# A change to a kernel

A Trainium2 kernel in Tile. Each change is traced through the code before it is run; then its result is given, and at the end why.

## The inputs

From the reference program:

~~~python
kernel_name = 'mk_decoder_preln_d2_seqx_r8_9a8519'
~~~

The reference program's inputs, by name, type and shape:

~~~text
x: float32 [16, 256, 128]
ctx_1024: float32 [16, 64, 128]
L0_attn_Wq: float32 [128, 1024]
L0_attn_Wk: float32 [128, 1024]
L0_attn_Wv: float32 [128, 1024]
L0_attn_Wo: float32 [1024, 128]
L0_attn_bo: float32 [128]
L0_xattn_W_lin: float32 [256, 128]
L0_xattn_b_lin: float32 [128]
L0_xattn_W_gate: float32 [256, 128]
L0_xattn_b_gate: float32 [128]
L0_ffn_ln_gamma: float32 [128]
L0_ffn_ln_beta: float32 [128]
L0_ffn_router_w: float32 [128, 8]
L0_ffn_gate_up_w: float32 [8, 128, 1024]
L0_ffn_down_w: float32 [8, 512, 128]
L0_ffn_shared_gate_up_w: float32 [128, 256]
L0_ffn_shared_down_w: float32 [128, 128]
L1_attn_qkv_w: float32 [384, 128]
L1_attn_qkv_b: float32 [384]
L1_attn_out_w: float32 [128, 128]
L1_attn_out_b: float32 [128]
L1_xattn_w_q: float32 [128, 128]
L1_xattn_w_kv: float32 [256, 128]
L1_xattn_w_out: float32 [128, 128]
L1_xattn_b_out: float32 [128]
L1_ffn_gate_w: float32 [128, 8]
L1_ffn_wg: float32 [8, 128, 64]
L1_ffn_wu: float32 [8, 128, 64]
L1_ffn_wd: float32 [8, 64, 128]
L1_ffn_sg: float32 [128, 128]
L1_ffn_su: float32 [128, 128]
L1_ffn_sd: float32 [128, 128]
~~~

## The kernel

This version passes the check below. Parts that the changes do not touch are left out, as marked.

~~~python
import math
from contextlib import ExitStack
import concourse.bass as bass
import concourse.tile as tile
from concourse import mybir
from concourse.masks import make_identity
from concourse._compat import with_exitstack
F32 = mybir.dt.float32
I32 = mybir.dt.int32
AF = mybir.ActivationFunctionType
ALU = mybir.AluOpType
AX = mybir.AxisListType
PSUM = bass.MemoryType.PSUM
P = 128
B, N, D = 16, 256, 128
S = 64
T = B * N
CH = 512
NCHUNK = T // CH
TPC = CH // P
H = 16
E = 8
LN_EPS = 1e-5
BIG = 1e30
def pipelined(units, stages, lags, background=()):
    background = list(background)
    n = len(units)
    for i in range(n + max(lags)):
        for stage, lag in zip(stages, lags):
            if 0 <= i - lag < n:
                stage(units[i - lag])
        if background:
            background.pop(0)()
    for piece in background:
        piece()
@with_exitstack
def kernel_body(ctx: ExitStack, tc: tile.TileContext, a: dict, out: bass.AP):
    nc = tc.nc
    const = ctx.enter_context(tc.tile_pool(name="const", bufs=1))
    resid = ctx.enter_context(tc.tile_pool(name="resid", bufs=1))
    work = ctx.enter_context(tc.tile_pool(name="work", bufs=2))
    small = ctx.enter_context(tc.tile_pool(name="small", bufs=4))
# ... lines 43 to 49 left out
    for c in range(NCHUNK):
        x.append(
            load(
                resid,
                [P, TPC, D],
                x_rows[c * CH : (c + 1) * CH, :].rearrange("(t p) d -> p t d", p=P),
# ... lines 56 to 58 left out
    ident = const.tile([P, P], F32, tag="ident", name="ident")
    make_identity(nc, ident)
    ones = const.tile([P, CH], F32, tag="ones", name="ones")
    nc.vector.memset(ones, 1.0)
    nhalf = const.tile([P, TPC], F32, tag="nhalf", name="nhalf")
    nc.vector.memset(nhalf, -0.5)
    phalf = const.tile([P, TPC], F32, tag="phalf", name="phalf")
    nc.vector.memset(phalf, 0.5)
    def layernorm_stats(src, tag):
        st = small.tile([P, TPC, 6], F32, tag="ln_st", name=f"st_{tag}")
        mv = small.tile([P, TPC, 2], F32, tag="ln_mv", name=f"mv_{tag}")
        for t in range(TPC):
            nc.vector.bn_stats(st[:, t, :], src[:, t, :])
        for t in range(TPC):
            nc.vector.bn_aggr(mv[:, t, :], st[:, t, :])
        ve = small.tile([P, TPC], F32, tag="ln_ve", name=f"ve_{tag}")
        nc.gpsimd.tensor_scalar(ve, mv[:, :, 1], LN_EPS, None, ALU.add)
        rstd = small.tile([P, TPC], F32, tag="ln_rstd", name=f"rstd_{tag}")
        nc.gpsimd.tensor_tensor(rstd, ve, nhalf, ALU.pow)
        return mv, rstd
    def normalise(dst, src, tag):
        mv, rstd = layernorm_stats(src, tag)
        for t in range(TPC):
            nc.vector.tensor_scalar(
                dst[:, t, :], src[:, t, :], mv[:, t, 0:1], rstd[:, t : t + 1],
                ALU.subtract, ALU.mult,
            )
    def transposed(psum_pool, ptag, src, tag):
        ps = psum_pool.tile([P, CH], F32, tag=ptag, name=f"tp_{tag}")
        for t in range(TPC):
            nc.tensor.transpose(ps[:, t * P : (t + 1) * P], src[:, t, :], ident)
        return ps
    def normed_T(dst, psum_pool, ptag, c, tag, xn=None):
        if xn is None:
            xn = work.tile([P, TPC, D], F32, tag="xn", name=f"xn_{tag}")
        normalise(xn, x[c], tag)
        nc.scalar.copy(dst, transposed(psum_pool, ptag, xn, tag))
    with ExitStack() as ph:
        DH = 64
        NPAIR = H // 2
        wpool = ph.enter_context(tc.tile_pool(name="w_a0", bufs=1))
        wq = load(wpool, [P, H * DH], a["L0_attn_Wq"], "wq", nc.scalar)
        wk = load(wpool, [P, H * DH], a["L0_attn_Wk"], "wk", nc.scalar)
        wv = load(wpool, [P, H * DH], a["L0_attn_Wv"], "wv", nc.scalar)
        wo = load(
            wpool, [P, NPAIR, D], a["L0_attn_Wo"].rearrange("(c p) d -> p c d", p=P), "wo",
            nc.scalar,
        )
        bo = load(wpool, [1, D], a["L0_attn_bo"].rearrange("(o d) -> o d", o=1), "bo", nc.scalar)
        strip = wpool.tile([P, H, 2 * P], F32, tag="strip", name="strip0")
        disti = wpool.tile([P, 2 * P], I32, tag="disti", name="disti0")
        nc.gpsimd.iota(disti, [[-1, 2 * P]], base=P, channel_multiplier=1)
        dist = wpool.tile([P, 2 * P], F32, tag="dist", name="dist0")
        nc.vector.tensor_copy(dist, disti)
        base = (2.0**8) ** (1.0 / H)
        for h in range(H):
            nc.vector.tensor_scalar(
                strip[:, h, :], dist, -1.0 / base ** (h + 1), None, ALU.mult
            )
            nc.gpsimd.affine_select(
                strip[:, h, :], strip[:, h, :], [[-1, 2 * P]], ALU.is_ge, BIG,
                base=P, channel_multiplier=1,
            )
# ... lines 122 to 140 stand in the diff
                    qkvp.tile([P, NPAIR, N], F32, tag="k", name=f"k0_{b}"),
                    qkvp.tile([P, 2, H * DH], F32, tag="v", name=f"v0_{b}"),
# ... lines 143 to 247 stand in the diff
                    nc.tensor.matmul(
# ... lines 249 to 291 stand in the diff
    ctx_nat = load(
        wpool, [P, B // 2, D],
        a["ctx_1024"].rearrange("b s d -> (b s) d").rearrange("(c p) d -> p c d", p=P),
        "ctx_nat",
    )
    wcat = wpool.tile([P, 2, 2, D], F32, tag="wcat", name="wcat")
    nc.sync.dma_start(wcat[:, :, 0, :], a["L0_xattn_W_lin"].rearrange("(k p) d -> p k d", p=P))
    nc.sync.dma_start(wcat[:, :, 1, :], a["L0_xattn_W_gate"].rearrange("(k p) d -> p k d", p=P))
    bcat = wpool.tile([1, 2, D], F32, tag="bcat", name="bcat")
    nc.sync.dma_start(bcat[:, 0, :], a["L0_xattn_b_lin"].rearrange("(o d) -> o d", o=1))
    nc.sync.dma_start(bcat[:, 1, :], a["L0_xattn_b_gate"].rearrange("(o d) -> o d", o=1))
    F0 = 512
    NF0 = F0 // P
    gam = load(wpool, [P, 1], a["L0_ffn_ln_gamma"].rearrange("(d o) -> d o", o=1), "gam")
    bet = load(wpool, [P, 1], a["L0_ffn_ln_beta"].rearrange("(d o) -> d o", o=1), "bet")
    rw0 = load(wpool, [P, E], a["L0_ffn_router_w"], "rw0")
    gu0 = load(w0pool, [P, E, 2 * F0], a["L0_ffn_gate_up_w"].rearrange("e d f -> d e f"), "gu0")
    dn0 = load(
        w0pool, [P, E * NF0, D],
        a["L0_ffn_down_w"].rearrange("e f d -> (e f) d").rearrange("(c p) d -> p c d", p=P),
        "dn0",
    )
    sgu0 = load(w0pool, [P, 2 * P], a["L0_ffn_shared_gate_up_w"], "sgu0")
    sdn0 = load(wpool, [P, D], a["L0_ffn_shared_down_w"], "sdn0")
    wqk1 = load(wpool, [P, 2, 4, P], a["L1_attn_wqk"], "wqk1", nc.scalar)
    wv1 = load(wpool, [P, D], a["L1_attn_wv"], "wv1", nc.scalar)
    bqk1 = load(
        wpool, [P, 8], a["L1_attn_bqk"].rearrange("o w g p -> p (o w g)"), "bqk1", nc.scalar
    )
    bv1 = load(wpool, [1, D], a["L1_attn_bv"], "bv1", nc.scalar)
    wo1 = wpool.tile([P, D], F32, tag="wo1", name="wo1")
    for s4 in range(4):
        for g in range(4):
            at, h = (s4 * 4 + g) * 8, 4 * g + (g + s4) % 4
            nc.sync.dma_start(wo1[at : at + 8, :], a["L1_attn_wo"][h * 8 : h * 8 + 8, :])
    bo1 = load(wpool, [1, D], a["L1_attn_out_b"].rearrange("(o d) -> o d", o=1), "bo1", nc.scalar)
# ... lines 328 to 346 left out
    for e in range(E):
        nc.vector.tensor_scalar(
            sel0[:, e, :], ones[0:E, 0:P], ident[0:E, e : e + 1], None, ALU.mult
        )
        nc.vector.tensor_scalar(
            sel1[:, e // 2, e % 2, :], ones[0:E, 0:I1], ident[0:E, e : e + 1], None, ALU.mult
# ... lines 353 to 357 left out
    ctxT = wpool.tile([P, B * S], F32, tag="ctxT", name="ctxT")
    with ExitStack() as ph:
        hold = ph.enter_context(tc.tile_pool(name="hold_x0", bufs=1))
# ... lines 361 to 365 left out
        for half in range(2):
            pc = ps_t.tile([P, 4, P], F32, tag="t", name=f"ctxT_{half}")
            for c in range(4):
                nc.tensor.transpose(pc[:, c, :], ctx_nat[:, half * 4 + c, :], ident)
            nc.vector.tensor_copy(
                ctxT[:, half * 512 : (half + 1) * 512].rearrange("p (c t) -> p c t", c=4), pc
            )
        xn, xnT, wcT = {}, {}, {}
        def prep(c):
            xn[c] = hold.tile([P, TPC, D], F32, tag=f"xn{c}", name=f"xnx0_{c}")
            xnT[c] = hold.tile([P, CH], F32, tag=f"xnT{c}", name=f"xnTx0_{c}")
            wcT[c] = hold.tile([P, CH], F32, tag=f"wcT{c}", name=f"wcT_{c}")
            normed_T(xnT[c], ps_t, "t", c, f"x0_{c}", xn[c])
        def attend(c):
            ps = ps_a.tile([P, N], F32, tag="a", name=f"ax0_{c}")
            for k in range(2):
                b = 2 * c + k
                nc.tensor.matmul(
                    ps[k * S : (k + 1) * S, :], ctxT[:, b * S : (b + 1) * S],
                    xnT[c][:, k * N : (k + 1) * N], start=True, stop=True,
                )
            lr = wk2.tile([P, N], F32, tag="lr", name=f"lr_{c}")
            nc.vector.tensor_scalar(lr, ps, 0.1, None, ALU.mult)
            nc.vector.tensor_tensor(lr, lr, ps, ALU.max)
            sq = wk2.tile([P, N], F32, tag="sq", name=f"sq_{c}")
            ss = small.tile([P, 1], F32, tag="ss", name=f"ss_{c}")
            nc.scalar.activation(sq, lr, AF.Square, accum_out=ss)
            nrm = small.tile([P, 1], F32, tag="nrm", name=f"nrm_{c}")
            nc.gpsimd.tensor_scalar(nrm, ss, 1e-8, None, ALU.add)
            nc.gpsimd.tensor_tensor(nrm, nrm, phalf[:, 0:1], ALU.pow)
            nc.gpsimd.tensor_scalar(nrm, nrm, 1e-8, None, ALU.add)
            r9 = small.tile([P, 1], F32, tag="r9", name=f"r9_{c}")
            nc.vector.reciprocal(r9, nrm)
            nc.vector.tensor_scalar(r9, r9, 9.0, None, ALU.mult)
            ex = wk2.tile([P, N], F32, tag="ex", name=f"ex_{c}")
            nc.scalar.activation(ex, lr, AF.Exp, scale=r9)
            for k in range(2):
                rows = slice(k * S, (k + 1) * S)
                pw = ps_w.tile([P, 2, N], F32, tag="w", name=f"wx0_{c}_{k}")
                nc.tensor.matmul(
                    pw[:, 0, :], ctx_nat[rows, c, :], ex[rows, :], start=True, stop=True
                )
                nc.tensor.matmul(
                    pw[:, 1, :], ones[rows, 0:P], ex[rows, :], start=True, stop=True
                )
                rc = wk2.tile([P, N], F32, tag="rc", name=f"rc_{c}_{k}")
                nc.vector.reciprocal(rc, pw[:, 1, :])
                nc.vector.tensor_tensor(
                    wcT[c][:, k * N : (k + 1) * N], pw[:, 0, :], rc, ALU.mult
                )
        def gate(c):
            ht = wk2.tile([P, TPC, D], F32, tag="ht", name=f"ht_{c}")
            gt = wk2.tile([P, TPC, D], F32, tag="gt", name=f"gt_{c}")
            for th in range(TPC // 2):
                ps = ps_h.tile([P, 2, 2, D], F32, tag="h", name=f"h_{c}_{th}")
                for tt in range(2):
                    t = th * 2 + tt
                    cols = slice(t * P, (t + 1) * P)
                    o = ps[:, tt, :, :]
                    nc.tensor.matmul(o, xnT[c][:, cols], wcat[:, 0, :, :], start=True, stop=False)
                    nc.tensor.matmul(o, wcT[c][:, cols], wcat[:, 1, :, :], start=False, stop=False)
                    nc.tensor.matmul(o, ones[0:1, 0:P], bcat, start=False, stop=True)
                ts2 = slice(th * 2, th * 2 + 2)
# ... lines 429 to 431 left out
            nc.gpsimd.tensor_tensor(df, xn[c], ht, ALU.subtract)
            nc.gpsimd.tensor_tensor(df, df, gt, ALU.mult)
            nc.vector.tensor_tensor(ht, ht, df, ALU.add)
            nc.vector.tensor_tensor(x[c], x[c], ht, ALU.add)
        prep(0)
        for c in range(NCHUNK):
            if c + 1 < NCHUNK:
                prep(c + 1)
            attend(c)
        for c in range(NCHUNK):
            gate(c)
    def route(lg, tag):
        def bc(t):
            return t.unsqueeze(2).to_broadcast([P, TPC, E])
        def new(what, shape=(P, TPC, E)):
            return small.tile(list(shape), F32, tag=f"r_{what}", name=f"{what}_{tag}", bufs=2)
        def first_max(src, k):
# ... lines 449 to 452 left out
            nc.vector.tensor_tensor(eq, eq, rev, ALU.mult)
# ... lines 454 to 459 left out
        nc.vector.scalar_tensor_tensor(rest, oh1, -BIG, lg, ALU.mult, ALU.add)
        m2, oh2 = first_max(rest, 2)
        dm = new("dm", (P, TPC))
        nc.vector.tensor_tensor(dm, m2, m1, ALU.subtract)
        e2 = new("e2", (P, TPC))
        nc.scalar.activation(e2, dm, AF.Exp)
        w1 = new("w1", (P, TPC))
        nc.vector.tensor_scalar(w1, e2, 1.0, None, ALU.add)
        nc.vector.reciprocal(w1, w1)
        w2 = new("w2", (P, TPC))
        nc.vector.tensor_tensor(w2, e2, w1, ALU.mult)
        nc.vector.tensor_tensor(oh1, oh1, bc(w1), ALU.mult)
        nc.vector.tensor_tensor(oh2, oh2, bc(w2), ALU.mult)
        comb = new("comb")
        nc.vector.tensor_tensor(comb, oh1, oh2, ALU.add)
        return comb
    def logits_of(psum_pool, ptag, srcT, rw, tag):
# ... lines 477 to 481 left out
        lg = small.tile([P, TPC, E], F32, tag="r_lg", name=f"lgs_{tag}", bufs=2)
        nc.vector.tensor_copy(lg, pl)
        return lg
    def weights_T(dst, psum_pool, ptag, comb, tag):
        pc = psum_pool.tile([E, CH], F32, tag=ptag, name=f"cT_{tag}")
        for t in range(TPC):
            nc.tensor.matmul(
                pc[:, t * P : (t + 1) * P], comb[:, t, :], ident, start=True, stop=True
            )
        nc.vector.tensor_copy(dst, pc)
    with ExitStack() as ph:
        xtp = ph.enter_context(tc.tile_pool(name="xt_f0", bufs=2))
# ... lines 494 to 496 left out
        ps_m = ph.enter_context(tc.tile_pool(name="ps_mf0", bufs=2, space=PSUM))
        ps_y = ph.enter_context(tc.tile_pool(name="ps_yf0", bufs=2, space=PSUM))
        xT, cT, mid = {}, {}, {}
        def prep1(c):
            xn = work.tile([P, TPC, D], F32, tag="xn", name=f"xnf0_{c}")
            normalise(xn, x[c], f"f0a_{c}")
            xn2 = work.tile([P, TPC, D], F32, tag="xn2", name=f"xn2f0_{c}")
            normalise(xn2, xn, f"f0b_{c}")
            mid[c] = xn2
        def prep2(c):
            xT[c] = xtp.tile([P, CH], F32, tag="xT", name=f"xTf0_{c}")
            ps = transposed(ps_m, "m", mid.pop(c), f"f0_{c}")
            nc.vector.tensor_scalar(xT[c], ps, gam, bet, ALU.mult, ALU.add)
        def prep3(c):
            mid[c] = route(logits_of(ps_m, "m", xT[c], rw0, f"f0_{c}"), f"f0_{c}")
        def prep4(c):
            cT[c] = xtp.tile([E, CH], F32, tag="cT", name=f"cTf0_{c}")
            weights_T(cT[c], ps_m, "m", mid.pop(c), f"f0_{c}")
        def experts(c):
            py = ps_y.tile([P, CH], F32, tag="y", name=f"yf0_{c}")
            pending = []
            state = {}
            def down(last):
                w, hh, first = pending.pop(0)
                nc.tensor.matmul(py, w, hh, start=first, stop=last)
            def piece(n, e, f):
                if e == E:
                    wg, wu, wd, xe = sgu0[:, 0:P], sgu0[:, P:], sdn0, xT[c]
                else:
                    if f == 0:
                        pc = ps_m.tile([P, CH], F32, tag="m", name=f"cb0_{c}_{e}")
                        nc.tensor.matmul(pc, sel0[:, e, :], cT[c], start=True, stop=True)
                        state["xe"] = wk3.tile([P, CH], F32, tag="xe", name=f"xe_{c}_{e}")
                        nc.vector.tensor_tensor(state["xe"], xT[c], pc, ALU.mult)
                    xe = state["xe"]
                    wg = gu0[:, e, f * P : (f + 1) * P]
                    wu = gu0[:, e, F0 + f * P : F0 + (f + 1) * P]
                    wd = dn0[:, e * NF0 + f, :]
                pg = ps_g.tile([P, CH], F32, tag="g", name=f"g0_{c}_{n}")
                pu = ps_u.tile([P, CH], F32, tag="u", name=f"u0_{c}_{n}")
                nc.tensor.matmul(pg, wg, xT[c], start=True, stop=True)
                nc.tensor.matmul(pu, wu, xe, start=True, stop=True)
                if len(pending) > 1:
                    down(False)
                gs = wk3.tile([P, CH], F32, tag="gs", name=f"gs0_{c}_{n}")
                nc.vector.tensor_scalar(gs, pg, -10.0, 10.0, ALU.max, ALU.min)
                nc.scalar.activation(gs, gs, AF.Silu)
                hh = wk3.tile([P, CH], F32, tag="hh", name=f"hh0_{c}_{n}", bufs=4)
                nc.vector.tensor_tensor(hh, gs, pu, ALU.mult)
                pending.append((wd, hh, n == 0))
            def finish():
# ... lines 548 to 550 left out
                nc.scalar.copy(ys, py.rearrange("p (t q) -> p t q", t=TPC))
                ps = transposed(ps_m, "m", ys, f"y0_{c}")
                nc.vector.tensor_tensor(
                    x[c], x[c], ps.rearrange("p (t d) -> p t d", t=TPC), ALU.add
                )
            order = [(E, 0)] + [(e, f) for e in range(E) for f in range(NF0)]
            return [lambda n=n, e=e, f=f: piece(n, e, f) for n, (e, f) in enumerate(order)], finish
        for step in (prep1, prep2, prep3, prep4):
            step(0)
        for c in range(NCHUNK):
            pieces, finish = experts(c)
            for n, piece in enumerate(pieces):
                piece()
                if c + 1 < NCHUNK:
                    for at, step in ((8, prep1), (14, prep2), (18, prep3), (26, prep4)):
                        if n == at:
# ... lines 567 to 569 left out
    def project_out(b, po, w, bias, sb_pool, psum_pool, tag):
        oT = sb_pool.tile([P, N], F32, tag="oT", name=f"oT_{tag}_{b}")
        nc.scalar.copy(oT, po)
        ps = psum_pool.tile([P, 2, D], F32, tag="m", name=f"y_{tag}_{b}")
        for it in range(2):
            nc.tensor.matmul(
                ps[:, it, :], oT[:, it * P : (it + 1) * P], w, start=True, stop=False
            )
            nc.tensor.matmul(ps[:, it, :], ones[0:1, 0:P], bias, start=False, stop=True)
        xs = x[b // 2][:, (b % 2) * 2 : (b % 2) * 2 + 2, :]
        nc.vector.tensor_tensor(xs, xs, ps, ALU.add)
    with ExitStack() as ph:
        DH1 = D // H
        NQ = H // 4
        cp = ph.enter_context(tc.tile_pool(name="c_a1", bufs=1))
        xtp = ph.enter_context(tc.tile_pool(name="xt_a1", bufs=2))
        qkvp = ph.enter_context(tc.tile_pool(name="qkv_a1", bufs=2))
        pp = ph.enter_context(tc.tile_pool(name="p_a1", bufs=10))
        ps_s = ph.enter_context(tc.tile_pool(name="ps_s1", bufs=4, space=PSUM))
        ps_m = ph.enter_context(tc.tile_pool(name="ps_m1", bufs=3, space=PSUM))
        ps_o = ph.enter_context(tc.tile_pool(name="ps_o1", bufs=1, space=PSUM))
        strip = cp.tile([P, H, 3 * P], F32, tag="strip", name="strip1")
# ... lines 592 to 596 left out
        nc.vector.tensor_scalar(ndist, dist, -1.0, None, ALU.mult)
        nc.vector.tensor_tensor(dist, dist, ndist, ALU.max)
        for h in range(H):
            nc.vector.tensor_scalar(strip[:, h, :], dist, 0.5**h, None, ALU.mult)
        vpad = []
        for i in range(2):
            vp = cp.tile([P, 2, H, 32], F32, tag=f"vpad{i}", name=f"vpad{i}")
            nc.gpsimd.memset(vp, 0.0)
            nc.gpsimd.memset(vp[:, :, :, DH1], 1.0)
            vpad.append(vp)
# ... lines 607 to 610 left out
        nc.vector.tensor_scalar(bqs, bqk1[:, 0:4], qscale, None, ALU.mult)
        xnT, qk, oa, on, probs, probsT = {}, {}, {}, {}, {}, {}
        def prep(c):
            xnT[c] = xtp.tile([P, CH], F32, tag="xnT", name=f"xnT1_{c}")
            normed_T(xnT[c], ps_m, "m", c, f"a1_{c}")
            nc.gpsimd.tensor_tensor(
                x[c], x[c], bob.unsqueeze(1).to_broadcast([P, TPC, D]), ALU.add
            )
        def qk_piece(b, which, g0):
            if b not in qk:
                qk[b] = (
                    qkvp.tile([P, 4, N], F32, tag="q", name=f"q1_{b}"),
                    qkvp.tile([P, 4, N], F32, tag="k", name=f"k1_{b}"),
                )
            lo = (b % 2) * N
            ps = ps_m.tile([P, 2, N], F32, tag="m", name=f"pqk1_{b}_{which}_{g0}")
            for u in range(2):
                nc.tensor.matmul(
                    ps[:, u, :], wqk1[:, which, g0 + u, :], xnT[b // 2][:, lo : lo + N],
                    start=True, stop=True,
                )
            for u in range(2):
                dst = qk[b][which][:, g0 + u, :]
                if which == 0:
                    nc.scalar.activation(
                        dst, ps[:, u, :], AF.Identity, bias=bqs[:, g0 + u : g0 + u + 1],
                        scale=qscale,
                    )
                else:
                    nc.vector.tensor_scalar(
                        dst, ps[:, u, :], bqk1[:, 4 + g0 + u : 5 + g0 + u], None, ALU.add
                    )
        def v_piece(b):
            lo = (b % 2) * N
            ps = ps_m.tile([P, 2, H, DH1], F32, tag="m", name=f"pv1_{b}")
            for jt in range(2):
                nc.tensor.matmul(
                    ps[:, jt, :, :].rearrange("p h d -> p (h d)"),
                    xnT[b // 2][:, lo + jt * P : lo + (jt + 1) * P], wv1, start=True, stop=True,
                )
            bv = bvb.rearrange("p (h d) -> p h d", h=H).unsqueeze(1)
            nc.vector.tensor_tensor(
                vpad[b % 2][:, :, :, 0:DH1], ps, bv.to_broadcast([P, 2, H, DH1]), ALU.add
            )
        def heads_of(s4):
            return [(4 * g + (g + s4) % 4, g, (g + s4) % 4) for g in range(4)]
        def scores(u):
# ... lines 658 to 661 left out
            for two in (quad[0:2], quad[2:4]):
                for it in range(2):
                    for h, g, r in two:
                        rows = slice(r * 32, (r + 1) * 32)
# ... lines 666 to 669 left out
            for h, _, _ in quad:
                pr = pp.tile([P, 2, N], F32, tag="pr", name=f"p1_{b}_{h}")
                nm = small.tile([P, 2], F32, tag="nm1", name=f"nm1_{b}_{h}", bufs=10)
                for it in range(2):
                    nc.vector.tensor_tensor_reduce(
                        out=pr[:, it, :], in0=ps[h][:, it, :],
                        in1=strip[:, h, (1 - it) * P : (1 - it) * P + N],
                        scale=1.0, scalar=3e38, op0=ALU.add, op1=ALU.min,
                        accum_out=nm[:, it : it + 1],
# ... lines 679 to 684 left out
        def flip(u):
            b, s4 = u
            for h, g, _ in heads_of(s4):
                pr = probs.pop((b, h))
                ps = ps_m.tile([P, 2, N], F32, tag="m", name=f"t1_{b}_{h}")
                for it in range(2):
                    for jt in range(2):
                        nc.tensor.transpose(
                            ps[:, jt, it * P : (it + 1) * P], pr[:, it, jt * P : (jt + 1) * P],
                            ident,
                        )
                pT = pp.tile([P, 2, N], F32, tag="pT", name=f"pT1_{b}_{h}")
                if g % 2:
                    nc.scalar.copy(pT, ps)
                else:
                    nc.vector.tensor_copy(pT, ps)
                probsT[b, h] = pT
        def values(u):
            b, s4 = u
            if s4 == 0:
                oa[b] = qkvp.tile([P, NQ, N], F32, tag="oa", name=f"oa1_{b}")
            po = ps_o.tile([P, N], F32, tag="o", name=f"o1_{b}_{s4}")
            for jt in range(2):
                for h, g, _ in heads_of(s4):
                    nc.tensor.matmul(
                        po[g * 32 : (g + 1) * 32, :], vpad[b % 2][:, jt, h, :],
                        probsT[b, h][:, jt, :], start=(jt == 0), stop=(jt == 1),
                    )
            for h, _, _ in heads_of(s4):
                del probsT[b, h]
            nc.scalar.copy(oa[b][:, s4, :], po)
        def normalise_out(b, it):
            if it == 0:
                on[b] = qkvp.tile([P, 2, H, DH1], F32, tag="on", name=f"on1_{b}")
# ... lines 719 to 725 left out
            rs = small.tile([P, H], F32, tag="rs1", name=f"rs1_{b}_{it}")
# ... lines 727 to 731 left out
        def project(b):
# ... lines 733 to 738 left out
            oT = qkvp.tile([P, 2, P], F32, tag="oT", name=f"oT1_{b}")
            nc.scalar.copy(oT, ps)
            return oT
        def add_out(b, oT):
# ... lines 743 to 745 left out
            xs = x[b // 2][:, (b % 2) * 2 : (b % 2) * 2 + 2, :]
            nc.vector.tensor_tensor(xs, xs, ps, ALU.add)
        with tc.manual_schedule(engines={mybir.EngineType.PE}):
# ... lines 749 to 757 left out
            units = [(b, s4) for b in range(B) for s4 in range(NQ)]
            held = {}
            for i in range(len(units) + 5):
                b, s4 = divmod(i, NQ)
                nxt = b + 1
                first, second = [], []
# ... lines 764 to 792 left out
    with ExitStack() as ph:
        cp = ph.enter_context(tc.tile_pool(name="c_x1", bufs=1))
        xtp = ph.enter_context(tc.tile_pool(name="xt_x1", bufs=2))
        kbp = ph.enter_context(tc.tile_pool(name="kb_x1", bufs=2))
        pp = ph.enter_context(tc.tile_pool(name="p_x1", bufs=3))
        ptp = ph.enter_context(tc.tile_pool(name="pt_x1", bufs=2))
        ps_s = ph.enter_context(tc.tile_pool(name="ps_sx1", bufs=2, space=PSUM))
        ps_t = ph.enter_context(tc.tile_pool(name="ps_tx1", bufs=1, space=PSUM))
        ps_o = ph.enter_context(tc.tile_pool(name="ps_ox1", bufs=1, space=PSUM))
        ps_m = ph.enter_context(tc.tile_pool(name="ps_mx1", bufs=1, space=PSUM))
        wq_u = cp.tile([P, D], F32, tag="wq_u", name="wq_u")
        wk_u = cp.tile([P, D], F32, tag="wk_u", name="wk_u")
        for dst, src in ((wq_u, wqx), (wk_u, wkx)):
# ... lines 806 to 822 left out
        for half in range(2):
            cols = slice(half * 512, (half + 1) * 512)
# ... lines 825 to 829 left out
        for b4 in range(0, B, 4):
# ... lines 831 to 840 left out
            for u in range(2):
                for m in range(4):
                    c0 = 2 * DH1 * m + DH1 * u
                    rows = slice(u * S, (u + 1) * S)
# ... lines 845 to 847 left out
        qx, kb, live = {}, {}, {}
        def prep(c):
            xnT = xtp.tile([P, CH], F32, tag="xnT", name=f"xnTx1_{c}")
            normed_T(xnT, ps_m, "m", c, f"x1_{c}")
            nc.gpsimd.tensor_tensor(
                x[c], x[c], boxb.unsqueeze(1).to_broadcast([P, TPC, D]), ALU.add
            )
            ps = ps_m.tile([P, CH], F32, tag="m", name=f"pqx_{c}")
            nc.tensor.matmul(ps, wq_u, xnT, start=True, stop=True)
            qx[c] = xtp.tile([P, CH], F32, tag="qx", name=f"qx_{c}")
            nc.scalar.activation(qx[c], ps, AF.Copy, scale=DH1**-0.5)
# ... lines 859 to 866 left out
        def scores(u):
            b, it = u
            lo = (b % 2) * N + it * P
            ps = ps_s.tile([P, H, S], F32, tag="s", name=f"sx_{b}_{it}")
            for half in range(2):
                hs = slice(half * 8, half * 8 + 8)
                nc.tensor.matmul(
                    ps[:, hs, :], qx[b // 2][:, lo : lo + P], kb[b][:, hs, :],
                    start=True, stop=True,
                )
            nm = small.tile([P, H], F32, tag="nmx", name=f"nmx_{b}_{it}")
            nc.vector.tensor_reduce(nm, ps, AX.X, ALU.max, negate=True)
            pr = pp.tile([P, H, S], F32, tag="pr", name=f"px_{b}_{it}")
            nc.vector.tensor_tensor(pr, ps, nm.unsqueeze(2).to_broadcast([P, H, S]), ALU.add)
            nc.scalar.activation(pr, pr, AF.Exp)
            sm = small.tile([P, H], F32, tag="smx", name=f"smx_{b}_{it}")
            nc.vector.tensor_reduce(sm, pr, AX.X, ALU.add)
            nc.vector.reciprocal(sm, sm)
            nc.gpsimd.tensor_tensor(pr, pr, sm.unsqueeze(2).to_broadcast([P, H, S]), ALU.mult)
            live[u] = pr
        def flip(u):
            b, it = u
            pr = live.pop(u)
            ps = ps_t.tile([P, 8, P], F32, tag="t", name=f"tx_{b}_{it}")
            for m in range(8):
                nc.tensor.transpose(
                    ps[:, m, :], pr[:, 2 * m : 2 * m + 2, :].rearrange("p h j -> p (h j)"), ident
                )
            if it == 0:
                live[b, "pT"] = ptp.tile([P, 8, 2, P], F32, tag="pT", name=f"pTx_{b}")
            nc.scalar.copy(live[b, "pT"][:, :, it, :], ps)
        def values(u):
            b, it = u
            if it == 0:
                return
            pT = live.pop((b, "pT"))
            po = ps_o.tile([P, N], F32, tag="o", name=f"ox_{b}")
            for m in range(4):
                for half in range(2):
                    nc.tensor.matmul(
                        po[half * S : (half + 1) * S, :], vbd[:, b, half, m, :],
                        pT[:, half * 4 + m, :, :].rearrange("p t i -> p (t i)"),
                        start=(m == 0), stop=(m == 3),
                    )
            oT = pp.tile([P, N], F32, tag="oT", name=f"oTx_{b}", bufs=2)
            nc.scalar.copy(oT, po)
            ps = ps_m.tile([P, 2, D], F32, tag="m", name=f"yx_{b}")
            for it in range(2):
                nc.tensor.matmul(
                    ps[:, it, :], oT[:, it * P : (it + 1) * P], wox, start=True, stop=True
                )
            xs = x[b // 2][:, (b % 2) * 2 : (b % 2) * 2 + 2, :]
            nc.vector.tensor_tensor(xs, xs, ps, ALU.add)
# ... lines 920 to 935 left out
        xtp = ph.enter_context(tc.tile_pool(name="xt_f1", bufs=2))
# ... lines 937 to 939 left out
        ps_m = ph.enter_context(tc.tile_pool(name="ps_mf1", bufs=2, space=PSUM))
# ... lines 941 to 1016 left out
    bias = np.asarray(inputs["L1_attn_qkv_b"]).reshape(16, 3, 8)
    w = [w[:, i].reshape(128, 128).T for i in range(3)]
    bias = [bias[:, i].reshape(1, 128) for i in range(3)]
# ... lines 1020 to 1045 left out
~~~

## The check

Each version is built for the chip and then run in the instruction-level simulator with its race detector on. The run must end, and the outputs must be finite and agree with the reference within bounds. A version can fail by a data race, a semaphore race, a deadlock, NaN or inf, wrong values, a read of memory that it has not written, or a refusal by the build. The simulator fills memory that was never written with NaN and refuses most reads of bytes that still belong to an earlier tile. Tile gives a tile its slot at its first write; tiles of one tag take their slots in the order in which the code first writes them, while other ready work may be reordered; a deadlock over slots is found when the kernel is built.

## Change 1, to the kernel above

~~~diff
--- before.py
+++ after.py
@@ -122,19 +122,41 @@
         bob = wpool.tile([P, D], F32, tag="bob", name="bob")
         xtp = ph.enter_context(tc.tile_pool(name="xt_a0", bufs=2))
         qkvp = ph.enter_context(tc.tile_pool(name="qkv_a0", bufs=2))
-        pp = ph.enter_context(tc.tile_pool(name="p_a0", bufs=10))
+        pp = ph.enter_context(tc.tile_pool(name="p_a0", bufs=8))
         ps_s = ph.enter_context(tc.tile_pool(name="ps_s0", bufs=4, space=PSUM))
         ps_m = ph.enter_context(tc.tile_pool(name="ps_m0", bufs=3, space=PSUM))
         ps_o = ph.enter_context(tc.tile_pool(name="ps_o0", bufs=1, space=PSUM))
-        NQ = H // 4
-        xnT, qkv, oT, probs, probsT = {}, {}, {}, {}, {}
-        def prep(c):
-            xnT[c] = xtp.tile([P, CH], F32, tag="xnT", name=f"xnT0_{c}")
-            normed_T(xnT[c], ps_m, "m", c, f"a0_{c}")
+        xnT, qkv, oT, lnv = {}, {}, {}, {}
+        ps_of, pr_of, nm_of, sm_of, tp_of, pT_of, o_of, m_of = ({} for _ in range(8))
+        def stats(c, t0):
+            if t0 == 0:
+                lnv[c] = small.tile([P, TPC, 2], F32, tag="ln_mv0", name=f"mv_a0_{c}", bufs=2)
+            for t in (t0, t0 + 1):
+                st = small.tile([P, 6], F32, tag="ln_st0", name=f"st_a0_{c}_{t}")
+                nc.vector.bn_stats(st, x[c][:, t, :])
+                nc.vector.bn_aggr(lnv[c][:, t, :], st)
+        def normed(c):
+            mv = lnv.pop(c)
+            ve = small.tile([P, TPC], F32, tag="ln_ve0", name=f"ve_a0_{c}", bufs=2)
+            nc.gpsimd.tensor_scalar(ve, mv[:, :, 1], LN_EPS, None, ALU.add)
+            rstd = small.tile([P, TPC], F32, tag="ln_rstd0", name=f"rstd_a0_{c}", bufs=2)
+            nc.gpsimd.tensor_tensor(rstd, ve, nhalf, ALU.pow)
+            xn = work.tile([P, TPC, D], F32, tag="xn", name=f"xn_a0_{c}")
+            for t in range(TPC):
+                nc.gpsimd.tensor_scalar(
+                    xn[:, t, :], x[c][:, t, :], mv[:, t, 0:1], rstd[:, t : t + 1],
+                    ALU.subtract, ALU.mult,
+                )
             nc.gpsimd.tensor_tensor(
                 x[c], x[c], bob.unsqueeze(1).to_broadcast([P, TPC, D]), ALU.add
             )
-        def qk_piece(b, pair, which):
+            lnv[c] = xn
+        def turn(c):
+            m_of["x", c] = transposed(ps_m, "m", lnv.pop(c), f"a0_{c}")
+        def turned(c):
+            xnT[c] = xtp.tile([P, CH], F32, tag="xnT", name=f"xnT0_{c}")
+            nc.scalar.copy(xnT[c], m_of.pop(("x", c)))
+        def qk_mm(b, pair, which):
             if b not in qkv:
                 qkv[b] = (
                     qkvp.tile([P, NPAIR, N], F32, tag="q", name=f"q0_{b}"),
@@ -143,105 +165,30 @@
                 )
             lo = (b % 2) * N
             w = (wq, wk)[which]
-            ps = ps_m.tile([P, 2, N], F32, tag="m", name=f"pqk0_{b}_{pair}")
+            ps = ps_m.tile([P, 2, N], F32, tag="m", name=f"pqk0_{b}_{pair}_{which}")
             for u in range(2):
                 nc.tensor.matmul(
                     ps[:, u, :], w[:, (pair + u) * P : (pair + u + 1) * P],
                     xnT[b // 2][:, lo : lo + N], start=True, stop=True,
                 )
+            m_of["qk", b, pair, which] = ps
+        def qk_out(b, pair, which):
             dst = qkv[b][which][:, pair : pair + 2, :]
-            if which == 0:
-                nc.scalar.activation(dst, ps, AF.Copy, scale=-(DH**-0.5))
-            elif pair % 4 == 0:
-                nc.scalar.copy(dst, ps)
-            else:
-                nc.vector.tensor_copy(dst, ps)
-        def v_piece(b, jt, half):
+            scale = (-(DH**-0.5), 1.0)[which]
+            nc.scalar.activation(dst, m_of.pop(("qk", b, pair, which)), AF.Copy, scale=scale)
+        def v_mm(b, jt, half):
             lo = (b % 2) * N
             ps = ps_m.tile([P, 512], F32, tag="m", name=f"pv0_{b}_{jt}_{half}")
-            cols = slice(half * 512, half * 512 + 512)
             nc.tensor.matmul(
-                ps, xnT[b // 2][:, lo + jt * P : lo + (jt + 1) * P], wv[:, cols],
-                start=True, stop=True,
-            )
-            if jt == 0:
-                nc.scalar.copy(qkv[b][2][:, jt, cols], ps)
-            else:
-                nc.vector.tensor_copy(qkv[b][2][:, jt, cols], ps)
-        def scores(u):
-            b, qd = u
-            q, k, _ = qkv[b]
-            heads = range(4 * qd, 4 * qd + 4)
-            ps = {h: ps_s.tile([P, 3 * P], F32, tag="s", name=f"s0_{b}_{h}") for h in heads}
-            for pair in (2 * qd, 2 * qd + 1):
-                for cols, iq, nk in (
-                    (slice(0, P), slice(0, P), P), (slice(P, 3 * P), slice(P, N), N)
-                ):
-                    for h in (2 * pair, 2 * pair + 1):
-                        rows = slice((h % 2) * DH, (h % 2 + 1) * DH)
-                        nc.tensor.matmul(
-                            ps[h][:, cols], q[rows, pair, iq], k[rows, pair, 0:nk],
-                            start=True, stop=True,
-                        )
-            for h in heads:
-                softmax(b, h, ps[h])
-        def softmax(b, h, ps):
-            pr = pp.tile([P, 3 * P], F32, tag="pr", name=f"p0_{b}_{h}")
-            nm = small.tile([P, 2], F32, tag="nm0", name=f"nm0_{b}_{h}", bufs=10)
-            sm = small.tile([P, 2], F32, tag="sm0", name=f"sm0_{b}_{h}", bufs=10)
-            rs = small.tile([P, 2], F32, tag="rs0", name=f"rs0_{b}_{h}", bufs=10)
-            parts = (
-                (0, slice(0, P), strip[:, h, P : 2 * P]),
-                (1, slice(P, 3 * P), strip[:, h, :]),
-            )
-            for it, cols, bias in parts:
-                nc.vector.tensor_tensor_reduce(
-                    out=pr[:, cols], in0=ps[:, cols], in1=bias, scale=1.0, scalar=3e38,
-                    op0=ALU.add, op1=ALU.min, accum_out=nm[:, it : it + 1],
-                )
-            for it, cols, _ in parts:
-                nc.scalar.activation(
-                    pr[:, cols], pr[:, cols], AF.Exp, bias=nm[:, it : it + 1], scale=-1.0,
-                    accum_out=sm[:, it : it + 1],
-                )
-            nc.vector.reciprocal(rs, sm)
-            for it, cols, _ in parts:
-                nc.gpsimd.tensor_scalar(
-                    pr[:, cols], pr[:, cols], rs[:, it : it + 1], 1.0, ALU.mult, ALU.mult
-                )
-            probs[b, h] = pr
-        def flip(u):
-            b, qd = u
-            for h in range(4 * qd, 4 * qd + 4):
-                pr = probs.pop((b, h))
-                ps = ps_m.tile([P, 3 * P], F32, tag="m", name=f"t0_{b}_{h}")
-                for blk in range(3):
-                    cols = slice(blk * P, (blk + 1) * P)
-                    nc.tensor.transpose(ps[:, cols], pr[:, cols], ident)
-                pT = pp.tile([P, 3 * P], F32, tag="pT", name=f"pT0_{b}_{h}")
-                nc.vector.tensor_copy(pT, ps)
-                probsT[b, h] = pT
-        def values(u):
-            b, qd = u
-            v = qkv[b][2]
-            if qd == 0:
-                oT[b] = qkvp.tile([P, NPAIR, N], F32, tag="oT", name=f"oT0_{b}")
-            po = ps_o.tile([P, 2, N], F32, tag="o", name=f"o0_{b}_{qd}")
-            for i in range(2):
-                pair = 2 * qd + i
-                for jt, c0 in ((0, 0), (1, P)):
-                    for h in (2 * pair, 2 * pair + 1):
-                        rows = slice((h % 2) * DH, (h % 2 + 1) * DH)
-                        pT = probsT[b, h]
-                        nc.tensor.matmul(
-                            po[rows, i, c0:N], v[:, jt, h * DH : (h + 1) * DH],
-                            pT[:, 0:N] if jt == 0 else pT[:, N:],
-                            start=(jt == 0), stop=(jt == 1),
-                        )
-            for h in range(4 * qd, 4 * qd + 4):
-                del probsT[b, h]
-            nc.scalar.copy(oT[b][:, 2 * qd : 2 * qd + 2, :], po)
-        def project_out(b):
+                ps, xnT[b // 2][:, lo + jt * P : lo + (jt + 1) * P],
+                wv[:, half * 512 : half * 512 + 512], start=True, stop=True,
+            )
+            m_of["v", b, jt, half] = ps
+        def v_out(b, jt, half):
+            nc.vector.tensor_copy(
+                qkv[b][2][:, jt, half * 512 : half * 512 + 512], m_of.pop(("v", b, jt, half))
+            )
+        def y_mm(b):
             ps = ps_m.tile([P, 2, D], F32, tag="m", name=f"y0_{b}")
             for it in range(2):
                 for pair in range(NPAIR):
@@ -249,43 +196,159 @@
                         ps[:, it, :], oT[b][:, pair, it * P : (it + 1) * P], wo[:, pair, :],
                         start=(pair == 0), stop=(pair == NPAIR - 1),
                     )
+            m_of["y", b] = ps
+        def y_out(b):
             xs = x[b // 2][:, (b % 2) * 2 : (b % 2) * 2 + 2, :]
-            nc.vector.tensor_tensor(xs, xs, ps, ALU.add)
-        with tc.manual_schedule(engines={mybir.EngineType.PE}):
+            nc.vector.tensor_tensor(xs, xs, m_of.pop(("y", b)), ALU.add)
+        def scores(u):
+            b, pair = u
+            q, k, _ = qkv[b]
+            heads = (2 * pair, 2 * pair + 1)
+            for h in heads:
+                ps_of[b, h] = ps_s.tile([P, 3 * P], F32, tag="s", name=f"s0_{b}_{h}")
+            for cols, iq, nk in (
+                (slice(0, P), slice(0, P), P), (slice(P, 3 * P), slice(P, N), N)
+            ):
+                for h in heads:
+                    rows = slice((h % 2) * DH, (h % 2 + 1) * DH)
+                    nc.tensor.matmul(
+                        ps_of[b, h][:, cols], q[rows, pair, iq], k[rows, pair, 0:nk],
+                        start=True, stop=True,
+                    )
+        PARTS = ((0, slice(0, P)), (1, slice(P, 3 * P)))
+        def greatest(u, i):
+            b, h = u[0], 2 * u[1] + i
+            ps = ps_of.pop((b, h))
+            pr = pr_of[b, h] = pp.tile([P, 3 * P], F32, tag="pr", name=f"p0_{b}_{h}")
+            nm = nm_of[b, h] = small.tile([P, 2], F32, tag="nm0", name=f"nm0_{b}_{h}", bufs=8)
+            for it, cols in PARTS:
+                nc.vector.tensor_tensor_reduce(
+                    out=pr[:, cols], in0=ps[:, cols],
+                    in1=strip[:, h, P : 2 * P] if it == 0 else strip[:, h, :],
+                    scale=1.0, scalar=3e38, op0=ALU.add, op1=ALU.min,
+                    accum_out=nm[:, it : it + 1],
+                )
+        def exponentials(u, i):
+            b, h = u[0], 2 * u[1] + i
+            pr, nm = pr_of[b, h], nm_of.pop((b, h))
+            sm = sm_of[b, h] = small.tile([P, 2], F32, tag="sm0", name=f"sm0_{b}_{h}", bufs=8)
+            for it, cols in PARTS:
+                nc.scalar.activation(
+                    pr[:, cols], pr[:, cols], AF.Exp, bias=nm[:, it : it + 1], scale=-1.0,
+                    accum_out=sm[:, it : it + 1],
+                )
+        def scaled(u, i):
+            b, h = u[0], 2 * u[1] + i
+            pr = pr_of[b, h]
+            rs = small.tile([P, 2], F32, tag="rs0", name=f"rs0_{b}_{h}", bufs=8)
+            nc.vector.reciprocal(rs, sm_of.pop((b, h)))
+            for it, cols in PARTS:
+                nc.gpsimd.tensor_scalar(
+                    pr[:, cols], pr[:, cols], rs[:, it : it + 1], 1.0, ALU.mult, ALU.mult
+                )
+        def flip(u, i):
+            b, h = u[0], 2 * u[1] + i
+            pr = pr_of.pop((b, h))
+            ps = tp_of[b, h] = ps_m.tile([P, 3 * P], F32, tag="m", name=f"t0_{b}_{h}")
+            for blk in range(3):
+                cols = slice(blk * P, (blk + 1) * P)
+                nc.tensor.transpose(ps[:, cols], pr[:, cols], ident)
+        def flipped(u, i):
+            b, h = u[0], 2 * u[1] + i
+            pT_of[b, h] = pp.tile([P, 3 * P], F32, tag="pT", name=f"pT0_{b}_{h}")
+            nc.vector.tensor_copy(pT_of[b, h], tp_of.pop((b, h)))
+        def values(u):
+            b, pair = u
+            v = qkv[b][2]
+            po = o_of[u] = ps_o.tile([P, N], F32, tag="o", name=f"o0_{b}_{pair}")
+            for jt, c0 in ((0, 0), (1, P)):
+                for h in (2 * pair, 2 * pair + 1):
+                    rows = slice((h % 2) * DH, (h % 2 + 1) * DH)
+                    pT = pT_of[b, h]
+                    nc.tensor.matmul(
+                        po[rows, c0:N], v[:, jt, h * DH : (h + 1) * DH],
+                        pT[:, 0:N] if jt == 0 else pT[:, N:],
+                        start=(jt == 0), stop=(jt == 1),
+                    )
+            for h in (2 * pair, 2 * pair + 1):
+                del pT_of[b, h]
+        def values_out(u):
+            b, pair = u
+            if pair == 0:
+                oT[b] = qkvp.tile([P, NPAIR, N], F32, tag="oT", name=f"oT0_{b}")
+            nc.scalar.copy(oT[b][:, pair, :], o_of.pop(u))
+        ordered = {
+            mybir.EngineType.PE, mybir.EngineType.DVE, mybir.EngineType.Activation
+        }
+        with tc.manual_schedule(engines=ordered):
             pb = ps_m.tile([P, D], F32, tag="m", name="pbob")
             nc.tensor.matmul(pb, ones[0:1, 0:P], bo, start=True, stop=True)
             nc.scalar.copy(bob, pb)
-            prep(0)
+            for t0 in (0, 2):
+                stats(0, t0)
+            normed(0)
+            turn(0)
+            turned(0)
             for pair in range(0, NPAIR, 2):
                 for which in range(2):
-                    qk_piece(0, pair, which)
-            for half in range(2):
-                for jt in range(2):
-                    v_piece(0, jt, half)
-            units = [(b, qd) for b in range(B) for qd in range(NQ)]
-            for i in range(len(units) + 2):
-                b, qd = divmod(i, NQ)
+                    qk_mm(0, pair, which)
+                    qk_out(0, pair, which)
+            units = [(b, p) for b in range(B) for p in range(NPAIR)]
+            n = len(units)
+            for i in range(n + 6):
+                b, p = divmod(i, NPAIR)
                 nxt = b + 1
-                first, second = [], []
+                def at(lag):
+                    return units[i - lag] if 0 <= i - lag < n else None
+                pieces = []
                 if nxt < B:
-                    first.append(lambda: qk_piece(nxt, 2 * qd, 0))
-                    second.append(lambda: qk_piece(nxt, 2 * qd, 1))
-                    second.append(lambda: v_piece(nxt, qd % 2, qd // 2))
-                if qd == 2 and b >= 1:
-                    second.append(lambda: project_out(b - 1))
-                if qd == 2 and nxt + 1 < B and (nxt + 1) % 2 == 0:
-                    first.insert(0, lambda: prep((nxt + 1) // 2))
-                if i < len(units):
-                    scores(units[i])
-                for piece in first:
-                    piece()
-                if 0 <= i - 1 < len(units):
-                    flip(units[i - 1])
-                for piece in second:
-                    piece()
-                if 0 <= i - 2 < len(units):
-                    values(units[i - 2])
-            project_out(B - 1)
+                    key = (nxt, p // 2 * 2, p % 2)
+                    pieces.append((lambda: qk_mm(*key), None, lambda: qk_out(*key)))
+                if b < B and p < 4:
+                    vkey = (b, p % 2, p // 2)
+                    pieces.append((lambda: v_mm(*vkey), lambda: v_out(*vkey), None))
+                if p == 5 and 1 <= b:
+                    pieces.append((lambda: y_mm(b - 1), lambda: y_out(b - 1), None))
+                if p == 7 and b % 2 == 0 and b // 2 + 1 < NCHUNK:
+                    c = b // 2 + 1
+                    pieces.append((lambda: turn(c), None, lambda: turned(c)))
+                for mm, _, _ in pieces:
+                    mm()
+                if at(3):
+                    flip(at(3), 0)
+                    flip(at(3), 1)
+                if at(0):
+                    scores(at(0))
+                if at(4):
+                    values(at(4))
+                if at(1):
+                    greatest(at(1), 0)
+                if at(2):
+                    scaled(at(2), 0)
+                for _, out_v, _ in pieces:
+                    if out_v:
+                        out_v()
+                if at(2):
+                    scaled(at(2), 1)
+                if at(1):
+                    greatest(at(1), 1)
+                if at(3):
+                    flipped(at(3), 0)
+                    flipped(at(3), 1)
+                if b % 2 == 0 and b // 2 + 1 < NCHUNK:
+                    if p in (1, 3):
+                        stats(b // 2 + 1, p - 1)
+                    elif p == 4:
+                        normed(b // 2 + 1)
+                if at(1):
+                    exponentials(at(1), 0)
+                for _, _, out_a in pieces:
+                    if out_a:
+                        out_a()
+                if at(1):
+                    exponentials(at(1), 1)
+                if at(4):
+                    values_out(at(4))
     wpool = ctx.enter_context(tc.tile_pool(name="w_rest", bufs=1))
     moe0 = ExitStack()
     w0pool = moe0.enter_context(tc.tile_pool(name="w_f0", bufs=1, side="right"))
~~~

### Trace

1. Hunks in order.
 - Hunk 1: pool `p_a0` goes from 10 to 8 slots per tag. The PSUM pools keep 4 ("s"), 3 ("m") and 1 ("o") slots.
 - `prep` becomes `stats` (VectorE), `normed` (GpSimd), `turn` (TensorE) and `turned` (ScalarE), with new `small` tags `ln_st0`, `ln_mv0`, `ln_ve0`, `ln_rstd0`.
 - `qk_piece` and `v_piece` split into `_mm` and `_out`.
 - Hunk 2: units become one head pair instead of four heads; softmax splits into `greatest`, `exponentials`, `scaled`; `flip` splits off `flipped`.
 - Hunk 3: `values` uses a `[P, N]` tile, `values_out` evacuates it, `y_mm`/`y_out` replace `project_out`, the manual order covers PE, DVE and Activation, and the loop runs `n + 6` trips.

2. Loop bounds. `units` has 16·8 = 128 entries, so i runs 0 to 133. The last, i = 133, gives b = 16, p = 5: `nxt` = 17 adds no qk piece, `b < B` fails, and `p == 5 and 1 <= b` adds `y_mm(15)`. Is oT[15] complete by then? Unit 127 reaches `values`/`values_out` at i = 131. It is. The lambdas capture `key`, `vkey`, `c` and `b` late, but all are called within the trip that set them, so each sees its own values.

3. Are q and k complete before `scores`? The prologue writes all four pair groups for b = 0. After that `key = (nxt, p // 2 * 2, p % 2)` gives (0,0),(0,1),(2,0),…,(6,1) over p = 0..7, so all eight pieces are written before trip 8·nxt. Slots: q[nxt] is first written at trip 8b and takes q[b-1]'s slot, last read by `scores` at 8b-1, earlier on PE.

4. Is v written in time? It has left the prologue. `vkey = (b, p % 2, p // 2)` gives (0,0),(1,0),(0,1),(1,1) at p = 0..3. `values` of unit (b,0) comes at 8b+4 and needs half 0, written at p = 0 and 1; pair 4 comes at 8b+8 and needs half 1, written by p = 3. For b = 15 `b < B` still holds. The slot of v[b-2] was last read at 8(b-1)+3, before trip 8b.

5. Normalisation. For b = 0: `stats(1, 0)` at p = 1, `stats(1, 2)` at p = 3, `normed(1)` at 4, `turn(1)` and `turned(1)` at 7. The first reader of xnT[1] is `qk_mm(2, 0, 0)` at b = 1, p = 0. At b = 14, c would be 8 and the guard stops it. xnT has two slots: xnT[c] is written at b = 2c-2, p = 7, while xnT[c-2] was last read by `v_mm` at b = 2c-3, p = 3. That is earlier.
 Order on x[c]: `stats` and the subtract read x[c] before the `bob` add is written in the code, and Tile orders these accesses across engines. `y_out` for batch 2c comes at b = 2c+1, after `normed(c)`.

6. Operand legality of `normed`. The GpSimd operands are `x[c]`, `mv`, `ve`, `nhalf`, `rstd`, `xn` and `bob`, all SBUF fp32. The PSUM page bars GpSimd from PSUM, and none of its operands is there. Both pointer scalars are fp32 `[P, 1]`. The Trainium skill does not say that GpSimd refuses two pointer scalars; the kernel already gives one such pointer to a GpSimd `tensor_scalar`. A small doubt is left.

7. Can the three "m" slots deadlock? In trip i with p = 0..3, PE writes qk, v, flip 0, flip 1: four tiles, and every evacuation stands later in the code. flip 1 stalls PE until a slot is freed.
 - By `v_out` on DVE: it follows `greatest(at(1), 0)`, which needs `scores(i-1)` from the previous trip, and `scaled(at(2), 0)`, which needs sums that ScalarE made in trip i-1.
 - By `qk_out` on ScalarE: it follows `exponentials(at(1), 0)`, which needs only that `greatest`.
 Nothing there needs flip 1, `scores(i)` or `values` of trip i. So the stall ends, whichever slot is handed out.

8. The same question at p = 7: qk, turn, flip 0, flip 1, with both outs on ScalarE. ScalarE's preceding instruction is the previous trip's `values_out`, fed by that trip's `values`, already past on PE. There is no cycle. At p = 5, y is freed by `y_out` on DVE just as v was. The prologue alternates mm and out with `pb` freed by ScalarE.

9. The other slots. "s": trip i writes two, trip i-1's two may be live, and those of i-2 were read by `greatest` in trip i-1; 4 suffices. "pr": written at lag 1, released by `flip` at lag 3, so 6 live against 8. "pT": written at lag 3, read at lag 4, so 4 against 8. `nm0` lives within a trip and `sm0` for two; `rs0` is freed by GpSimd. "o": one slot; `values` of trip i waits for `values_out` of trip i-1, whose ScalarE predecessors depend only on trip i-1 or earlier. oT: oT[b+1] is first written at 8b+12, and oT[b-1] is read by `y_mm` at 8b+5. All close.

10. PSUM rules. In `values`, head 2·pair writes rows 0:64 and its neighbour 64:128, which are different quadrants, so one `start` cannot clear the other's written-bits; the PSUM page gives the zero region as bank × quadrants written. jt = 0 writes columns 0:256 with start, jt = 1 adds to P:N. In `scores`, the two heads use different row tiles but separate PSUM tiles, so separate banks. `[P, 3P]` fp32 is 1536 bytes, inside a bank.

11. Values. pr blocks are (i0,j0),(i1,j0),(i1,j1); transposed, `pT[:, 0:N]` is jt 0 over all i, and `pT[:, N:]` is jt 1 over i1, matching c0 = P. The q scale stays -(DH^-0.5), with min and exp scale -1.0 as before; k uses scale 1.0. `scaled` multiplies pr after `exponentials` and before `flip`, at lags 1, 2 and 3. In trip i, `scaled(at(2))` is traced before `exponentials(at(1))` but concerns another unit.

12. Names and space. Do later phases use removed names? `NQ`, `prep`, `units` and `project_out` are defined again in later code before use. `small` loses 6 slots and gains 10 of at most 32 data bytes, while `p_a0` loses four slots of 1536 bytes in this phase. Growth is small; the total cannot be formed.

13. Weighing. No fault followed to an end. The riskiest access is flip 1's first write as fourth "m" tile over three slots; `out_v()` on DVE, or `out_a()` on ScalarE, closes it without needing PE to advance. Remaining doubt lies in how the builder handles three manually ordered engines and in the GpSimd two-pointer form. The forecast is a pass.

Verdict before the run: it passes the check (chance of passing: 85 in 100).

### Result

The version passed the check. It also gave the right result on a Trainium2 chip.

## Why change 1 passed

A near version deadlocked:

~~~text
DeadlockException: Deadlock detected!
Tile v0_2_635 (needed by I-668, InstTensorCopy from kernel.py::188) is waiting for a slot of tag 'v' of pool 'qkv_a0' (bufs=2); all of that tag's slots are held by v0_0_232, v0_1_279.
Tile pqk0_2_0_1_689 (needed by I-690, InstMatmult from kernel.py::170) is waiting for a slot of tag 'm' of pool 'ps_m0' (bufs=3); all of that tag's slots are held by pv0_2_0_0_639, t0_0_10_641, t0_0_11_645.
If the tiles on a line above must be live at the same time, raise bufs= for their tag or give some of them another tag.
  line 1111, in kernel: with tile.TileContext(nc) as tc:
~~~

From that version to this one:

~~~diff
--- before.py
+++ after.py
@@ -294,8 +294,4 @@
                     qk_mm(0, pair, which)
                     qk_out(0, pair, which)
-            for half in range(2):
-                for jt in range(2):
-                    v_mm(0, jt, half)
-                    v_out(0, jt, half)
             units = [(b, p) for b in range(B) for p in range(NPAIR)]
             n = len(units)
@@ -309,7 +305,7 @@
                     key = (nxt, p // 2 * 2, p % 2)
                     pieces.append((lambda: qk_mm(*key), None, lambda: qk_out(*key)))
-                    if p % 2 == 0:
-                        vkey = (nxt, p // 2 % 2, p // 4)
-                        pieces.append((lambda: v_mm(*vkey), lambda: v_out(*vkey), None))
+                if b < B and p < 4:
+                    vkey = (b, p % 2, p // 2)
+                    pieces.append((lambda: v_mm(*vkey), lambda: v_out(*vkey), None))
                 if p == 5 and 1 <= b:
                     pieces.append((lambda: y_mm(b - 1), lambda: y_out(b - 1), None))
@@ -354,6 +350,4 @@
                 if at(4):
                     values_out(at(4))
-            y_mm(B - 1)
-            y_out(B - 1)
     wpool = ctx.enter_context(tc.tile_pool(name="w_rest", bufs=1))
     moe0 = ExitStack()
~~~

The place most easily broken is the two-slot `v` tag of `qkv_a0`. `if b < B and p < 4:` with `vkey = (b, p % 2, p // 2)` starts filling v[b] at trip 8b. The last `values` on v[b-2] runs at trip 8(b-2)+7+4 = 8b-5, so its slot has been read out by then.

The near version used `vkey = (nxt, p // 2 % 2, p // 4)`. It first wrote v[2] at trip 8, while v[0] is read until trip 11 (unit (0, 7) at lag 4). The message has `v0_2_635` waiting on `v0_0_232` and `v0_1_279`. With VectorE in manual order, that blocked copy also holds back both `flipped` calls of trip 8. So `pv0_2_0_0_639`, `t0_0_10_641` and `t0_0_11_645` keep all three `m` slots. TensorE stops at trip 9 on `pqk0_2_0_1_689` and never reaches the `values` of trip 11 that would free v[0].

The rule comes from the message and the code: on an ordered engine, a tile's first write must not precede work that its slot's release needs.

The trace in hindsight. Step 4 decided it: "last read at 8(b-1)+3, before trip 8b" recounts correctly, 8b-5 against 8b. Step 7 closes the `m` slots, but for `v_out` it lists only engine predecessors; its wait for a `v` slot is closed only by step 4.

Step 1 is false in "Hunk 2: units become one head pair": the `units` lines stand in hunk 3, as do the new `greatest`, `exponentials`, `scaled` and `flipped`. The split of `v_piece` and both `_out` functions, listed under hunk 1, stand in hunk 2.

Step 8 is false in "ScalarE's preceding instruction is the previous trip's `values_out`": `exponentials(at(1), 0)` stands between it and the `out_a` loop. That needs `greatest` of a unit scored one trip earlier, so no cycle follows.

Step 13 ranks the `m` tag riskiest; the near run shows the `v` slot as the root.

The pass settles step 6's doubt about two pointer scalars on GpSimd and the doubt about three ordered engines.

To carry over. When a software-pipelined loop fixes the order of several engines, compare for each tag the trip of a tile's first write with the trips of the last accesses of the tiles that hold the tag's slots, and check that for at least one of them nothing queued behind a blocked write is needed to reach that last access.
